# A change to a kernel

A Trainium2 kernel in Tile. Each change is traced through the code before it is run; then its result is given, and at the end why.

## The inputs

The reference program's inputs, by name, type and shape:

~~~text
x: float32 [8, 512, 256]
ctx_1024: float32 [8, 64, 256]
mask_BxSxS2_ik1: int32 [8, 512, 64]
L0_attn_W_q: float32 [256, 256]
L0_attn_W_k: float32 [256, 256]
L0_attn_W_v: float32 [256, 256]
L0_attn_W_o: float32 [256, 256]
L0_attn_W_down_kv: float32 [256, 64]
L0_attn_W_up_k: float32 [64, 256]
L0_attn_W_up_v: float32 [64, 256]
L0_ffn_W_exp: float32 [256, 1024]
L0_ffn_b_exp: float32 [1024]
L0_ffn_up_weights: float32 [10, 512, 2, 2]
L0_ffn_up_bias: float32 [1024]
L0_ffn_down_weights: float32 [10, 512, 2, 2]
L0_ffn_W_con: float32 [1024, 256]
L0_ffn_b_con: float32 [256]
L0_ffn_down_bias: float32 [256]
L1_attn_wq: float32 [1024, 256]
L1_attn_w_kv_down: float32 [128, 256]
L1_attn_w_k_up: float32 [1024, 128]
L1_attn_w_v_up: float32 [1024, 128]
L1_attn_wo: float32 [256, 1024]
L1_xattn_Wq1: float32 [256, 512]
L1_xattn_Wk1: float32 [256, 512]
L1_xattn_Wv1: float32 [256, 512]
L1_xattn_Wk2: float32 [256, 512]
L1_xattn_Wv2: float32 [256, 512]
L1_xattn_Wo: float32 [512, 256]
L1_xattn_bo: float32 [256]
L1_ffn_gamma: float32 [256]
L1_ffn_beta: float32 [256]
L1_ffn_router_w: float32 [8, 256]
L1_ffn_W1: float32 [8, 256, 1024]
L1_ffn_W2: float32 [8, 1024, 256]
~~~

## The kernel

This version passes the check below. Parts that the changes do not touch are left out, as marked.

~~~python
from contextlib import ExitStack, contextmanager
from functools import partial
import numpy as np
import concourse.bass as bass
import concourse.tile as tile
from concourse import mybir
from concourse._compat import with_exitstack
from concourse.masks import make_identity
F32 = mybir.dt.float32
I32 = mybir.dt.int32
AF = mybir.ActivationFunctionType
ALU = mybir.AluOpType
AX = mybir.AxisListType
PSUM = bass.MemoryType.PSUM
P = 128
S = 512
D = 256
S2 = 64
NT = S // P
KC = D // P
NEG = -1.0e30
LN_EPS = 1e-5
PE = mybir.EngineType.PE
ALL = {PE, mybir.EngineType.Activation, mybir.EngineType.DVE, mybir.EngineType.Pool}
SLOT = 2048
TILES = 2
def _pipeline(units, stages, later=None, pieces=1):
    units = list(units)
# ... lines 29 to 33 left out
        for _ in range(pieces):
# ... lines 35 to 39 left out
def decoder_kernel(ctx: ExitStack, tc: tile.TileContext, a: dict, out: bass.AP):
    nc = tc.nc
    NB = a["x"].shape[0]
    NE = a["mo_w1"].shape[0]
    REGION = NB * S
    ETILES = REGION // P
# ... lines 46 to 49 left out
    const = ctx.enter_context(tc.tile_pool(name="const", bufs=1))
    ring = ctx.enter_context(tc.tile_pool(name="ring", bufs=8))
    work = ctx.enter_context(tc.tile_pool(name="work", bufs=2))
    pp = {}
    @contextmanager
    def psum(name, s, t, o):
        pool_of = partial(tc.tile_pool, space=PSUM, reuse_waits="tile")
# ... lines 57 to 63 left out
    def phase(name):
        return tc.tile_pool(name=name, bufs=2, side="right", reuse_waits="tile")
    def slot(name):
        return ring.tile([P, SLOT], F32, tag="slot", name=name)
    def s_tile(name):
        return pp["s"].tile([P, 2, 512], F32, tag="s", name=name)
    def t_tile(name):
        return pp["t"].tile([P, 4, P], F32, tag="t", name=name)
    def o_tile(name):
        return pp["o"].tile([P, 512], F32, tag="o", name=name)
    def u_tile(name):
        return t_tile(name).rearrange("p i n -> p (i n)") if pp["one"] else o_tile(name)
    n_evac = [0]
    def evac(dst, src):
        n_evac[0] += 1
        if n_evac[0] % 2:
            dve.tensor_copy(dst, src)
        else:
            act.copy(dst, src)
    ident = const.tile([P, P], F32, name="ident")
    make_identity(nc, ident)
    mhalf = const.tile([P, NT], F32, name="mhalf")
# ... lines 86 to 97 left out
    xs = [const.tile([P, NT, D], F32, name=f"x{b}") for b in range(NB)]
# ... lines 99 to 147 left out
    def transposed(dst, src, width=D):
        for c in range(width // P):
            t = t_tile("tT")
# ... lines 151 to 153 left out
    def x_transposed(b):
        xT = work.tile([P, KC, S], F32, tag="xT", name="xT")
        transposed(xT, xs[b])
        return xT
    def norm_tiles():
        return [work.tile([P, NT, n], F32, tag=tag, name=tag) for tag, n in (("st", 6), ("mv", 2))]
    def statistics(norm, r, tiles):
        st, mv = norm
        for i in tiles:
            dve.bn_stats(st[:, i, :], r[:, i, :])
            dve.bn_aggr(mv[:, i, :], st[:, i, :])
# ... lines 165 to 169 left out
        ve = work.tile([P, NT], F32, tag="ve", name="ve")
        rs = work.tile([P, NT], F32, tag="rs", name="rs")
        dve.tensor_scalar(ve, mv[:, :, 1], LN_EPS, None, ALU.add)
        pool.tensor_tensor(rs, ve, mhalf, ALU.pow)
        def scaling(held=lambda instruction: instruction):
# ... lines 175 to 189 left out
    def r_tile():
        return work.tile([P, NT, D], F32, tag="r", name="r", bufs=1)
    def project_and_norm(b, lhs, w, n, plus, later=None):
        r = r_tile()
        def piece(i2):
            o = u_tile("o_out").rearrange("p (i n) -> p i n", i=2)
            for j in range(2):
                i = 2 * i2 + j
                for c in range(n):
                    pe.matmul(
                        o[:, j, :],
                        lhsT=lhs[:, c, i * P : (i + 1) * P],
                        rhs=w[:, c, :],
                        start=(c == 0),
                        stop=(c == n - 1),
                    )
            dve.tensor_tensor(r[:, 2 * i2 : 2 * i2 + 2, :], o, plus[:, 2 * i2 : 2 * i2 + 2, :], ALU.add)
            if i2 == NT // 2 - 1:
                normed(xs[b], r)
        for i2 in range(NT // 2):
            if later is None:
                piece(i2)
            else:
                later.append(partial(piece, i2))
    def p_tile(n=S, bufs=3):
        return ph.tile([P, 2, n], F32, tag="p", name="p", bufs=bufs)
    def pt_tile(bufs=2):
        return ph.tile([P, 2, NT, P], F32, tag="pt", name="pt", bufs=bufs)
    def col(name, n):
        return work.tile([P, n], F32, tag=name, name=name, bufs=4)
    def masked_softmax(s, p, m, n, scale, sums, at):
        nm = col("nm", 2)
        for j in range(2):
            dve.tensor_tensor_reduce(
                out=p[:, j, 0:n],
                in0=s[:, j, 0:n],
                in1=m,
                scale=-scale,
                scalar=3.0e38,
                op0=ALU.add,
                op1=ALU.min,
                accum_out=nm[:, j : j + 1],
            )
        for j in range(2):
            act.activation(
                p[:, j, 0:n], p[:, j, 0:n], AF.Exp,
                bias=nm[:, j : j + 1], scale=-1.0, accum_out=sums[:, at + j : at + j + 1],
            )
    def probs_transposed(p, pt, n):
        for j in range(2):
            t = t_tile("tP")
# ... lines 241 to 243 left out
    def butterfly_ops(bfly, bias_row, ahead=4):
# ... lines 245 to 275 left out
        waiting, coefs, last = [], 0, None
        for fetch, run, mult in stages():
            waiting.append((fetch and fetch(), run, mult))
            coefs += fetch is not None
            while coefs == ahead:
                w, run, mult = waiting.pop(0)
# ... lines 282 to 285 left out
        for w, run, mult in waiting:
# ... lines 287 to 289 left out
    live = {}
    def nothing(*_):
        pass
    def l0_prepare(b):
        def turn(c):
            if c == 0:
                live["xT", b] = work.tile([P, KC, S], F32, tag="xT", name="xT")
            t = t_tile("tT")
            for i in range(NT):
                pe.transpose(t[:, i, :], xs[b][:, i, c * P : (c + 1) * P], ident)
            act.copy(live["xT", b][:, c, :], t.rearrange("p i n -> p (i n)"))
        def latent():
            xT = live["xT", b]
            latT = work.tile([P, S], F32, tag="lat", name="lat")
            o = t_tile("o_lat").rearrange("p i n -> p (i n)")
            for k in range(KC):
                pe.matmul(o, lhsT=wlat[:, k, :], rhs=xT[:, k, :], start=(k == 0), stop=(k == KC - 1))
            act.copy(latT, o)
            live["lat", b] = latT
        def values(half):
            latT = live["lat", b]
# ... lines 311 to 327 left out
        act.activation(k, s, AF.Identity, bias=aug)
# ... lines 329 to 344 left out
    def l0_maxima(b, g, i):
# ... lines 346 to 348 left out
        pairs = [s_tile("s_sc") for _ in range(2)]
# ... lines 350 to 352 left out
        def most(heads):
            for h in heads:
                dve.tensor_tensor_reduce(
# ... lines 356 to 358 left out
                    scale=1.0,
# ... lines 360 to 362 left out
                    accum_out=mx[:, i, h : h + 1],
                )
        def diagonals():
            for h in range(4):
                dve.tensor_scalar(
# ... lines 368 to 373 left out
                    accum_out=unread[:, h : h + 1],
# ... lines 375 to 395 left out
        live[name, b, g] = t
    def l0_probs(b, g, kt):
# ... lines 398 to 401 left out
        heads = [(s2[h // 2][:, h % 2, :], h, slice(32 * h, 32 * h + 32)) for h in range(4)]
# ... lines 403 to 411 left out
        for s in s2:
            pt = ph.tile([P, 2, S], F32, tag="pt", name="pt", bufs=2)
# ... lines 414 to 452 left out
    def l0_output(b):
        made = {}
        def turn(c):
            if c == 0:
                if b == NB - 1:
                    made["aT"] = work.tile([P, KC, S], F32, tag="xT", name="aT")
                else:
                    made["aT"] = ph.tile([P, KC, S], F32, tag="aT", name="aT", bufs=1)
            aT = made["aT"]
            t = t_tile("tT")
            for i in range(NT):
                pe.transpose(t[:, i, :], live["att", b][:, i, c * P : (c + 1) * P], ident)
            act.copy(aT[:, c, :], t.rearrange("p i n -> p (i n)"))
        def product(i2):
            if i2 == 0:
                made["r"], made["norm"] = r_tile(), norm_tiles()
            aT, r = made["aT"], made["r"]
            o = t_tile("o_out").rearrange("p (j i) n -> p j (i n)", j=2)
            for j in range(2):
                i = 2 * i2 + j
                for c in range(KC):
                    pe.matmul(
                        o[:, j, :], lhsT=aT[:, c, i * P : (i + 1) * P], rhs=wo0[:, c, :], start=(c == 0), stop=(c == KC - 1)
                    )
            dve.tensor_tensor(r[:, 2 * i2 : 2 * i2 + 2, :], o, xs[b][:, 2 * i2 : 2 * i2 + 2, :], ALU.add)
            if b == NB - 1:
                statistics(made["norm"], r, (2 * i2, 2 * i2 + 1))
                if i2 == 1:
                    normed(xs[b], r, on_act=True, then=ends, norm=made["norm"])
        def scaled_parts():
# ... lines 483 to 492 left out
            ve = work.tile([P, NT], F32, tag="ve", name="ve")
            rs = work.tile([P, NT], F32, tag="rs", name="rs")
# ... lines 495 to 503 left out
    with tc.tile_pool(name="bfly", bufs=1, side="right") as bfly, phase("l0_self") as ph, psum("a", 3, 1, 1):
# ... lines 505 to 514 left out
        units = [(b, g) for b in range(NB) for g in range(4)]
# ... lines 516 to 518 left out
        with tc.manual_schedule(engines=ALL):
            turn0, turn1, latent, values0, values1 = l0_prepare(0)
# ... lines 521 to 547 left out
            output, parts = None, iter(())
            for n, (b, g) in enumerate(units):
# ... lines 550 to 552 left out
                ahead = units[n + 3] if n + 3 < len(units) else None
                after = units[n + 1] if n + 1 < len(units) else None
                if g == 0:
                    before = l0_prepare(b + 1) if b + 1 < NB else [nothing] * 5
                turn0, turn1, latent, values0, values1 = before
                turned0, turned1, product0, product1, scaled_parts = output or [nothing] * 4 + [None]
# ... lines 559 to 586 left out
                for kt in range(NT):
                    rest = l0_maxima(*maxima.pop(0)) if maxima else [nothing, nothing]
# ... lines 589 to 613 left out
                    if kt == 2 and n and g == 0:
                        output = l0_output(b - 1)
# ... lines 616 to 633 left out
    wqT = slot("wqT").rearrange("p (c n) -> p c n", c=KC)
    kd_ku = slot("kd_ku")
    wkdT = kd_ku[:, 0:256].rearrange("p (c n) -> p c n", c=KC)
    wkuT = kd_ku[:, 256:1280]
    wvuT = slot("vu")[:, 0:1024]
    tabs = slot("tabs")
    cs = tabs[:, 0:1024].rearrange("p (t n) -> p t n", t=2)
    causal = tabs[:, 1024:1536]
    def weights_of_layer_1():
# ... lines 643 to 649 left out
        sp.dma_start(out=causal, in_=a["causal"])
    def turned_x(b, xT=None):
        if xT is None:
            xT = work.tile([P, KC, S], F32, tag="xT", name="xT")
        for c in range(KC):
            t = t_tile("tT")
            for i in range(NT):
                pe.transpose(t[:, i, :], xs[b][:, i, c * P : (c + 1) * P], ident)
            act.copy(xT[:, c, :], t.rearrange("p i n -> p (i n)"))
        return xT
    def l0x_keys(b):
        bd = ph.tile([P, KC, 8, S2], F32, tag="bd", name="bd")
        for c in range(KC):
            pool.tensor_tensor(
                bd[:, c],
                ctxT[:, c, b * S2 : (b + 1) * S2].unsqueeze(1).to_broadcast([P, 8, S2]),
                hmask.unsqueeze(2).to_broadcast([P, 8, S2]),
# ... lines 667 to 670 left out
        bias = ph.tile([P, NT, S2], F32, tag="bias", name="bias")
        dve.tensor_scalar(bias, mi, 1.0, 4.0e9, ALU.subtract, ALU.mult)
        live["bd", b], live["bias", b] = bd, bias
    def l0x_scores(b, i):
        xT, bd, bias = live["xT", b], live["bd", b], live["bias", b]
        if i == 0:
            live["sums", b] = ph.tile([P, NT, 16], F32, tag="sums", name="sums")
        ss = [s_tile("s_xs") for _ in range(2)]
        for c in range(KC):
            for r in range(4):
                quarter = slice(32 * r, 32 * r + 32)
                pe.matmul(
                    ss[r // 2][:, r % 2, c * P : (c + 1) * P],
                    lhsT=xT[quarter, c, i * P : (i + 1) * P],
# ... lines 685 to 689 left out
        mx = col("mx16", 16)
        for j, s in enumerate(ss):
            dve.tensor_tensor(
                p[:, 8 * j : 8 * j + 8].rearrange("p (r h) k -> p r h k", r=2),
                s[:, :, 0 : 2 * P].rearrange("p r (h k) -> p r h k", k=S2),
                bias[:, i, :].unsqueeze(1).unsqueeze(1).to_broadcast([P, 2, 4, S2]),
# ... lines 696 to 698 left out
        pool.tensor_tensor(p, p, mx.unsqueeze(2).to_broadcast([P, 16, S2]), ALU.subtract)
        live["p", b, i] = p
    def l0x_exps(b, i):
        act.activation(live["p", b, i], live["p", b, i], AF.Exp, scale=0.25)
    def l0x_sums(b, i):
        dve.tensor_reduce(live["sums", b][:, i, :], live["p", b, i], AX.X, ALU.add)
    def l0x_transposes(b, i):
        pf = live.pop(("p", b, i)).rearrange("p h k -> p (h k)")
        if i == 0:
            live["pt", b] = ph.tile([P, 8, S], F32, tag="pt", name="pt", bufs=1)
        pt = live["pt", b]
        for c in range(2):
            t = t_tile("tP")
            for h in range(4):
                pe.transpose(t[:, h, :], pf[:, (4 * c + h) * P : (4 * c + h + 1) * P], ident)
            act.copy(pt[:, 4 * c : 4 * c + 4, i * P : (i + 1) * P], t)
    def l0x_values(b):
        pt = live.pop(("pt", b))
        s = s_tile("s_xpv")
        for c in range(KC):
            for r in range(4):
                pe.matmul(
                    s[32 * r : 32 * r + 32, c, :],
                    lhsT=v2[b % 2][:, 4 * c + r, :],
                    rhs=pt[:, 2 * r + c, :],
# ... lines 724 to 727 left out
        for c in range(KC):
            act.copy(oT[:, c, :], s[:, c, :])
        live["oT", b] = oT
        if b + 2 < NB:
            l0x_context(b + 2)
    def l0x_context(b):
        for j in range(2):
            sp.dma_start(
                out=v2[b % 2][64 * j : 64 * (j + 1), :, 16 * j : 16 * (j + 1)],
                in_=a["ctx"][b * S2 : (b + 1) * S2, :].rearrange("k (h two n) -> k h two n", two=2, n=16)[:, :, j, :],
            )
    def l0x_back(b):
        oT, sums = live.pop(("oT", b)), live.pop(("sums", b))
        rsum = ph.tile([P, NT, 16], F32, tag="rsum16", name="rsum16")
        for i in range(NT):
            dve.reciprocal(
                rsum[:, i, :].rearrange("p (c r e) -> p c r e", c=KC, r=4),
                sums[:, i, :].rearrange("p (r c e) -> p c r e", c=KC, r=4),
            )
        rx = ph.tile([P, NT, D], F32, tag="rx", name="rx", bufs=1)
        for i2 in range(2):
            t = t_tile("tO")
            for j in range(2):
                i = 2 * i2 + j
                for c in range(KC):
                    pe.transpose(t[:, 2 * j + c, :], oT[:, c, i * P : (i + 1) * P], ident)
            two = slice(2 * i2, 2 * i2 + 2)
            dve.tensor_tensor(
                rx[:, two, :].rearrange("p i (h n) -> p (i h) n", n=16),
                t.rearrange("p i (h n) -> p (i h) n", n=16),
                rsum[:, two, :].rearrange("p i h -> p (i h)").unsqueeze(2).to_broadcast([P, 32, 16]),
                ALU.mult,
            )
            (pool if b else dve).tensor_tensor(rx[:, two, :], rx[:, two, :], xs[b][:, two, :], ALU.add)
        normed(xs[b], rx, on_act=True, then=backs)
    pieces, backs, ends, pluses = [], [], [], []
    def ffn(b):
        xT = turned_x(b, ph.tile([P, KC, S], F32, tag="xF", name="xF", bufs=1))
        made = {}
        def up(f):
            s = o_tile("s_h") if f % 2 else t_tile("s_h").rearrange("p i n -> p (i n)")
            for c in range(KC):
                pe.matmul(
                    s,
                    lhsT=wup[:, c, f * P : (f + 1) * P],
                    rhs=xT[:, c, :],
# ... lines 774 to 776 left out
            act.activation(gates[f], s, AF.Gelu, bias=upb[:, f : f + 1])
        def plus():
            made["xb"] = work.tile([P, NT, D], F32, tag="att", name="xb")
            pool.tensor_tensor(made["xb"], xs[b], dnb.unsqueeze(1).to_broadcast([P, NT, D]), ALU.add)
        def down(n):
            if n == 0:
                made["r"] = r_tile()
            xb, r = made["xb"], made["r"]
            i, half = n // 2, n % 2
            i2, j = i // 2, i % 2
            if j == 0 and half == 0:
                made["o"] = (t_tile("o_out").rearrange("p i n -> p (i n)") if i2 else o_tile("o_out")).rearrange(
                    "p (i n) -> p i n", i=2
                )
            for f in range(4 * half, 4 * half + 4):
                pe.matmul(
                    made["o"][:, j, :],
# ... lines 794 to 800 left out
            two = slice(2 * i2, 2 * i2 + 2)
            dve.tensor_tensor(r[:, two, :], made["o"], xb[:, two, :], ALU.add)
            if i2 == 1:
                normed(xs[b], r, on_act=True, then=ends)
        pluses.append(plus)
        pieces.extend(partial(up, f) for f in range(8))
        pieces.extend(partial(down, n) for n in range(2 * NT))
    with phase("l0_context_ffn") as ph, tc.manual_schedule(engines=ALL):
# ... lines 809 to 813 left out
        live["xT", 0] = turned_x(0)
# ... lines 815 to 818 left out
        def wdn_piece(f):
            t = t_tile("tW")
            for j in range(4):
                pe.transpose(t[:, j, :], wdnT[:, j % 2, (f + j // 2) * P : (f + j // 2 + 1) * P], ident)
            act.copy(wdn[:, f : f + 2, :].rearrange("p f n -> p (f n)"), t.rearrange("p j n -> p (j n)"))
        steps_ = [(b, i) for b in range(NB) for i in range(NT)]
        turn0, turn1, product0, product1, _ = unfinished
        def some(n):
            for _ in range(n):
                if pieces:
                    pieces.pop(0)()
        def run(queue):
            if queue:
                queue.pop(0)()
        for n, aside in enumerate((None, turn0, turn1, product0)):
# ... lines 834 to 837 left out
        for n in range(NT):
            l0x_sums(*steps_[n])
            l0x_transposes(*steps_[n])
        l0x_keys(1)
        live["xT", 1] = turned_x(1)
        l0x_values(0)
        for f in range(0, 8, 2):
            wdn_piece(f)
        l0x_scores(*steps_[NT])
        l0x_back(0)
        product1()
        l0x_exps(*steps_[NT])
        run(backs)
        ffn(0)
        run(pluses)
        for n in range(NT + 1, len(steps_) + 3):
            b, i = n // NT, n % NT
            early = b == 1 or n == 2 * NT
            if i == 2 and b > 1:
                run(backs)
            if n < len(steps_):
                l0x_scores(b, i)
            if n <= len(steps_):
                l0x_sums(*steps_[n - 1])
                l0x_transposes(*steps_[n - 1])
            if i == 1:
                run(ends)
            if i == 1 and b > 1:
                l0x_back(b - 1)
            some(2)
            if i == 0:
                l0x_values(b - 1)
            if n < len(steps_):
                l0x_exps(b, i)
            if i == 2 and b + 1 < NB:
                live["xT", b + 1] = turned_x(b + 1)
            some(1 if early else 2)
            if i == 0 and b + 1 < NB:
                l0x_keys(b + 1)
            elif i == 1 and b == 1:
                l0x_keys(b + 1)
            if i == 3:
                run(pluses)
            if i == 2 and b > 1:
                ffn(b - 1)
        run(pluses)
        run(ends)
        while pieces:
            run(pieces)
        run(ends)
    turned = slot("turned").rearrange("p (two j n) -> p two j n", two=2, j=2)
    woT1 = slot("woT1").rearrange("p (c n) -> p c n", c=8)
    sp.dma_start(out=woT1, in_=rows(a["at_woT"]))
    def big_tile(name, bufs=1):
        return ph.tile([P, 8, S], F32, tag="big", name=name, bufs=bufs)
    dram = ctx.enter_context(tc.tile_pool(name="dram", bufs=1, space=bass.MemoryType.DRAM))
    rows_in = dram.tile([NE * REGION, ROW], F32, name="rows_in")
    total = dram.tile([NB * S + P, D], F32, name="total")
    keep = ctx.enter_context(tc.tile_pool(name="routing", bufs=1))
    inumbers = keep.tile([P, NB * NT + NE], I32, name="inumbers")
    numbers = keep.tile([P, NB * NT + NE], F32, name="numbers")
    tokens_at = keep.tile([P, NB * NT + 1], F32, name="tokens_at")
    pool.iota(inumbers[:, 0 : NB * NT + 1], pattern=[[P, NB * NT + 1]], base=0, channel_multiplier=1)
    dve.tensor_copy(tokens_at, inumbers[:, 0 : NB * NT + 1])
    zero = keep.tile([P, ROW], F32, name="zero")
    pool.memset(zero, 0.0)
    dve.tensor_copy(zero[:, D + NE : D + NE + 1], tokens_at[:, NB * NT : NB * NT + 1])
# ... lines 905 to 985 stand in the diff
    def l1_transposes(b, c, m):
# ... lines 987 to 1009 stand in the diff
            n = 0
            for k, block in enumerate(l1_blocks(m)):
                cols = slice(block[0][0] * P, (block[-1][0] + 1) * P)
                for j in range(2):
                    pe.matmul(
                        o[64 * j : 64 * (j + 1), cols],
                        lhsT=v[:, k, 64 * j : 64 * (j + 1)],
                        rhs=pt[:, j, n : n + len(block), :].rearrange("p k n -> p (k n)"),
                        start=(k == 0),
# ... lines 1019 to 1056 stand in the diff
    wq1 = q1_k1[:, 0:1024].rearrange("p (c n) -> p c n", c=KC)
    wk1 = q1_k1[:, 1024:2048].rearrange("p (c n) -> p c n", c=KC)
    wv1 = v1_k2[:, 0:1024].rearrange("p (c n) -> p c n", c=KC)
    wk2 = v1_k2[:, 1024:2048].rearrange("p (c n) -> p c n", c=KC)
    wv2 = v2_o[:, 0:1024].rearrange("p (c n) -> p c n", c=KC)
    wo1 = v2_o[:, 1024:2048].rearrange("p (c n) -> p c n", c=4)
    for dst, name in ((wk2, "xa_wk2"), (wv2, "xa_wv2"), (wq1, "xa_wq1"), (wk1, "xa_wk1"), (wv1, "xa_wv1"), (wo1, "xa_wo")):
        sp.dma_start(out=dst, in_=rows(a[name]))
    NC2 = NB * S2
    HALF = (S + S2) // 2
    k2 = slot("k2").rearrange("p (c n) -> p c n", c=4)
    pts = [[slot("pt").rearrange("p (k n) -> p k n", k=NT) for _ in range(2)] for _ in range(2)]
    for c in range(4):
        o = u_tile("o_k2")
        for kc in range(KC):
            pe.matmul(
                o[:, 0:NC2],
                lhsT=wk2[:, kc, c * P : (c + 1) * P],
                rhs=ctxT[:, kc, :],
                start=(kc == 0),
                stop=(kc == KC - 1),
            )
        evac(k2[:, c, 0:NC2], o[:, 0:NC2])
    def l1x_context_values(b):
        o = t_tile("o_v2").rearrange("p i n -> p (i n)")
        for kc in range(KC):
            pe.matmul(o, lhsT=ctxT[:, kc, b * S2 : (b + 2) * S2], rhs=wv2[:, kc, :], start=(kc == 0), stop=(kc == KC - 1))
        both = work.tile([P, S], F32, tag="lat", name="both")
        act.copy(both, o)
        for n in range(2):
            vx = vxs[(b + n) % 4]
            for j in range(2):
                heads = [t.rearrange("p (h two n) -> p h two n", two=2, n=S2)[:, :, j, :] for t in (vx, both)]
                sp.dma_start(out=heads[0][S2 * j : S2 * (j + 1)], in_=heads[1][S2 * n : S2 * (n + 1)])
    def l1x_share(b):
        live["xT", b] = work.tile([P, KC, S], F32, tag="xT", name="xT")
        for c in range(KC):
            t = t_tile("tT")
            for i in range(NT):
                pe.transpose(t[:, i, :], xs[b][:, i, c * P : (c + 1) * P], ident)
            act.copy(live["xT", b][:, c, :], t.rearrange("p i n -> p (i n)"))
    def l1x_project(b, c, what):
        xT = live["xT", b]
        cols = slice(c * P, (c + 1) * P)
        o = o_tile("o_qkv")
        if what < 2:
            for kc in range(KC):
                pe.matmul(o, lhsT=(wq1, wk1)[what][:, kc, cols], rhs=xT[:, kc, :], start=(kc == 0), stop=(kc == KC - 1))
        if what == 0:
            q = ph.tile([P, S], F32, tag="q", name="q")
            act.mul(q, o, 0.125)
            live["q", b, c] = q
        elif what == 1:
            k = ph.tile([P, S + 2 * S2], F32, tag="k", name="k")
            act.copy(k[:, S2 : S2 + S], o)
            for h, at in ((0, S2 + S), (64, 0)):
                dve.tensor_copy(k[h : h + 64, at : at + S2], k2[h : h + 64, c, b * S2 : (b + 1) * S2])
            live["k", b, c] = k
        else:
            for j in range(NT):
                for kc in range(KC):
                    pe.matmul(
                        o[:, j * P : (j + 1) * P],
                        lhsT=xT[:, kc, j * P : (j + 1) * P],
                        rhs=wv1[:, kc, cols],
                        start=(kc == 0),
                        stop=(kc == KC - 1),
                    )
            v = ph.tile([P, NT, P], F32, tag="vc", name="vc", bufs=3)
            act.copy(v.rearrange("p j n -> p (j n)"), o)
            live["v", b, c] = v
    def l1x_scores(b, c, i):
        q, k = live["q", b, c], live["k", b, c]
        p = p_tile(S + S2, bufs=4)
        sums = col("sums", 4)
        nm = col("nm", 2)
        ss = [s_tile("s_sc")[:, :, 0:HALF] for _ in range(2)]
        for t in range(2):
            for j, s in enumerate(ss):
                h = 64 * j
                at = S2 * (1 - j) + HALF * t
                pe.matmul(
                    s[:, t, :], lhsT=q[h : h + 64, i * P : (i + 1) * P], rhs=k[h : h + 64, at : at + HALF], start=True, stop=True
                )
        for j, s in enumerate(ss):
            dve.tensor_reduce(nm[:, j : j + 1], s, AX.XY, ALU.max, negate=True)
        live["s", b, c, i] = ss, p, sums, nm
    def l1x_exps(b, c, i):
        ss, p, sums, nm = live.pop(("s", b, c, i))
        for j, s in enumerate(ss):
            act.activation(
                p[:, j, :].rearrange("p (t n) -> p t n", t=2), s, AF.Exp, bias=nm[:, j : j + 1], accum_out=sums[:, j : j + 1]
            )
        live["p", b, c, i] = p, sums
    def l1x_scaling(b, c, i):
        p, sums = live["p", b, c, i]
        scaled(p, sums, S + S2)
    def l1x_transposes(b, c, i, meanwhile):
        p, _ = live.pop(("p", b, c, i))
        p = p.rearrange("p j n -> p (j n)")
        if i == 0:
            live["pt", b, c] = pts[c % 2], ph.tile([P, S], F32, tag="pt2", name="pt2")
        pt, pt2 = live["pt", b, c]
        t = t_tile("tP2")[:, 0, :]
        pe.transpose(t, p[:, S : S + P], ident)
        act.copy(pt2[:, i * P : (i + 1) * P], t)
        meanwhile()
        for j, copy in ((0, dve.tensor_copy), (1, act.copy)):
            t = t_tile("tP")
            for k in range(NT):
                pe.transpose(t[:, k, :], p[:, (S + P) * j + k * P : (S + P) * j + (k + 1) * P], ident)
            copy(pt[j][:, :, i * P : (i + 1) * P], t)
    def l1x_values(b, c):
        o = o_tile("o_pv")
        pt, pt2 = live.pop(("pt", b, c))
        v, vx = live.pop(("v", b, c)), vxs[b % 4]
        for k in range(NT):
            for j in range(2):
                pe.matmul(
                    o[64 * j : 64 * (j + 1)], lhsT=v[:, k, 64 * j : 64 * (j + 1)], rhs=pt[j][:, k, :], start=(k == 0), stop=False
# ... lines 1177 to 1180 left out
        if c == 0:
            live["aT", b] = big_tile("aT")
        act.copy(live["aT", b][:, c, :], o)
    def l1x_out(b):
        made = {}
        def halves_of(dst, src, norm, two):
            st, mv = norm
            for i in range(2 * two, 2 * two + 2):
                dve.bn_stats(st[:, i, :], src[:, i, :])
                dve.bn_aggr(mv[:, i, :], st[:, i, :])
            if two:
                ve, rs = [work.tile([P, NT], F32, tag=n, name=n) for n in ("ve", "rs")]
                dve.tensor_scalar(ve, mv[:, :, 1], LN_EPS, None, ALU.add)
                pool.tensor_tensor(rs, ve, mhalf, ALU.pow)
                return rs
        def fresh():
            return work.tile([P, NT, 6], F32, tag="st", name="st"), work.tile([P, NT, 2], F32, tag="mv", name="mv")
        def scale(dst, src, norm, rs, two):
            for i in range(2 * two, 2 * two + 2):
                dve.tensor_scalar(dst[:, i, :], src[:, i, :], norm[1][:, i, 0:1], rs[:, i : i + 1], ALU.subtract, ALU.mult)
        def plus():
            made["xb"], made["norm"] = work.tile([P, NT, D], F32, tag="att", name="xb"), fresh()
            pool.tensor_tensor(made["xb"], xs[b], bo1.unsqueeze(1).to_broadcast([P, NT, D]), ALU.add)
        def product(i2):
            if i2 == 0:
                made["r"] = r_tile()
            aT, r = live["aT", b], made["r"]
            o = t_tile("o_out").rearrange("p (i m) n -> p i (m n)", i=2)
            for j in range(2):
                i = 2 * i2 + j
                for c in range(4):
                    pe.matmul(o[:, j, :], lhsT=aT[:, c, i * P : (i + 1) * P], rhs=wo1[:, c, :], start=(c == 0), stop=(c == 3))
            two = slice(2 * i2, 2 * i2 + 2)
            dve.tensor_tensor(r[:, two, :], o, made["xb"][:, two, :], ALU.add)
            made["rs"] = halves_of(xs[b], r, made["norm"], i2)
        def first_scaling(two):
            scale(xs[b], made["r"], made["norm"], made["rs"], two)
            if two == 0:
                made["norm2"] = fresh()
            made["rs2"] = halves_of(None, xs[b], made["norm2"], two)
        def second_scaling(two):
            if two == 0:
                live["z", b] = keep.tile([P, NT, ROW], F32, tag="zr", name="z")
            z = live["z", b]
            scale(z[:, :, 0:D], xs[b], made["norm2"], made["rs2"], two)
            if two == 1:
                dve.tensor_scalar(xs[b], xs[b], 2.0, None, ALU.mult)
                sp.dma_start(out=total[b * S : (b + 1) * S, :].rearrange("(i p) d -> p i d", p=P), in_=xs[b])
        return [plus] + [partial(f, n) for f in (product, first_scaling, second_scaling) for n in range(2)]
# ... lines 1230 to 1249 left out
    def e_tile(name):
        return work.tile([P, NT, NE], F32, tag=name, name=name, bufs=1)
    def e_col(name):
        return work.tile([P, NT], F32, tag=name, name=name, bufs=1)
    def over_e(c):
        return c.unsqueeze(2).to_broadcast([P, NT, NE])
    def over_i(c):
        return c.unsqueeze(1).to_broadcast([P, NT, NE])
    def route_transposes(b):
        z = live["z", b]
        xnT = work.tile([P, KC, S], F32, tag="xT", name="xnT")
        for c in range(KC):
            t = t_tile("tZ")
            for i in range(NT):
                pe.transpose(t[:, i, :], z[:, i, c * P : (c + 1) * P], ident)
            act.activation(
# ... lines 1266 to 1268 left out
                bias=gb[:, 1, c : c + 1],
                scale=gb[:, 0, c : c + 1],
            )
        live["xnT", b] = xnT
    def route_odds(b):
        xnT = live.pop(("xnT", b))
        o = u_tile("o_r")[:, 0 : NT * NE].rearrange("p (i e) -> p i e", e=NE)
# ... lines 1276 to 1286 left out
        dve.tensor_tensor(pr, o, over_e(top), ALU.subtract)
        act.activation(pr, pr, AF.Exp, scale=1.0 / 1.5)
# ... lines 1289 to 1302 left out
    def route_picks(b):
        pr = live["pr", b]
        rest = e_tile("rest")
        picks = [greatest(e_tile("pick0"), pr)]
        live["picks", b] = picks, rest
        dve.scalar_tensor_tensor(rest, picks[0], -2.0, pr, ALU.mult, ALU.add)
    def route_seconds(b):
        pr, (picks, rest) = live.pop(("pr", b)), live.pop(("picks", b))
        picks.append(greatest(e_tile("pick1"), rest))
# ... lines 1312 to 1321 left out
        tiles = picked.rearrange("p i e -> p (i e)")
# ... lines 1323 to 1346 left out
    def passed(dst, c, less, every, op):
        at = steps[:, 0 : ETILES : every]
# ... lines 1349 to 1391 left out
    LATE = DOUBLES - EARLY
# ... lines 1393 to 1404 left out
    def late_blocks():
        tiles, pairs, cum, more = e_vec("tiles"), e_vec("pairs"), e_vec("cum2"), e_vec("more")
# ... lines 1407 to 1422 left out
        order, singles = [], list(range(LATE, n - 1))
# ... lines 1424 to 1430 left out
    def moe_load(n, into):
        at, _, size = where[n]
# ... lines 1433 to 1443 left out
    def moe_pre(n):
# ... lines 1445 to 1448 left out
        for c in range(KC):
            for i in range(size):
                pe.transpose(t[:, size * c + i, :], xr[:, i, c * P : (c + 1) * P], ident)
            act.activation(
# ... lines 1453 to 1455 left out
                bias=gb[:, 1, c : c + 1],
                scale=gb[:, 0, c : c + 1],
            )
        live["xnT", n] = xnT
    def moe_up(n):
        size = where[n][2]
        _, w1, _, _ = live["load", n]
# ... lines 1463 to 1480 left out
    def moe_down(n):
        _, mine, size = where[n]
        h = live.pop(("h", n))
        xr, _, w2, cells = live.pop(("load", n))
# ... lines 1485 to 1515 left out
    with phase("l1_context") as ph, tc.manual_schedule(engines=ALL):
# ... lines 1517 to 1523 left out
        for what in range(3):
            l1x_project(0, 0, what)
        for n in range(len(steps_) + NT):
# ... lines 1527 to 1540 left out
            elif n >= NT:
                pb, pc = steps_[n - NT][:2]
                l1x_values(pb, pc)
                if pc == 3 and pb < NB - 1:
# ... lines 1545 to 1548 left out
                    ats = list(range(len(after)))
                    if pb == NB - 2:
                        ats = [0, 1, 2, 3, 3, 4, 4, 5, 6, 7, 7, 8, 9, 10, 11]
# ... lines 1552 to 1580 left out
    ph = ctx.enter_context(phase("l1_experts"))
# ... lines 1582 to 1588 left out
    halves = [h for _ in range(NB // 2) for h in slot("last").rearrange("p (b i d) -> b p i d", b=2, i=NT)]
# ... lines 1590 to 1593 left out
        normed(y, halves[b], on_act=True)
        act.dma_start(out=out[b].rearrange("(p i) d -> p i d", p=P), in_=y)
def _shape_constants():
# ... lines 1597 to 1606 left out
    causal = np.zeros((P, S), f)
# ... lines 1608 to 1673 left out
~~~

## The check

Each version is built for the chip and then run in the instruction-level simulator with its race detector on. The run must end, and the outputs must be finite and agree with the reference within bounds. A version can fail by a data race, a semaphore race, a deadlock, NaN or inf, wrong values, a read of memory that it has not written, or a refusal by the build. The simulator fills memory that was never written with NaN and refuses most reads of bytes that still belong to an earlier tile. Tile gives a tile its slot at its first write; tiles of one tag take their slots in the order in which the code first writes them, while other ready work may be reordered; a deadlock over slots is found when the kernel is built.

## Change 1, to the kernel above

~~~diff
--- before.py
+++ after.py
@@ -905,81 +905,111 @@
     fills = rows_in.rearrange("(n r p) d -> n p r d", p=P, r=NT)
     for n in range(NE * REGION // (NT * P)):
         sp.dma_start(out=fills[n], in_=zero.unsqueeze(1).to_broadcast([P, NT, ROW]))
-    def l1_prepare(b, c):
-        cols = slice(c * P, (c + 1) * P)
-        def turn():
-            live["xT", b] = x_transposed(b)
-        def latent():
-            xT = live["xT", b]
-            latT = work.tile([P, S], F32, tag="lat", name="lat")
-            o = u_tile("o_lat")
-            for k in range(KC):
-                pe.matmul(o, lhsT=wkdT[:, k, :], rhs=xT[:, k, :], start=(k == 0), stop=(k == KC - 1))
-            evac(latT, o)
-            live["lat", b] = latT
-        def q_and_k():
-            xT, latT = live["xT", b], live["lat", b]
-            s = s_tile("s_q")
-            for kc in range(KC):
-                pe.matmul(s[:, 0, :], lhsT=wqT[:, kc, cols], rhs=xT[:, kc, :], start=(kc == 0), stop=(kc == KC - 1))
-            pe.matmul(s[:, 1, :], lhsT=wkuT[:, cols], rhs=latT, start=True, stop=True)
-            qk = ph.tile([P, 2, S], F32, tag="qk", name="qk", bufs=3)
-            other = turned[:, c % 2]
-            dve.tensor_tensor(qk, s, cs[:, 0, :].unsqueeze(1).to_broadcast([P, 2, S]), ALU.mult)
-            dve.tensor_tensor(other, s, cs[:, 1, :].unsqueeze(1).to_broadcast([P, 2, S]), ALU.mult)
-            for h in range(0, P, 32):
-                g = h ^ 32
-                pool.dma_start(out=qk[h : h + 32], in_=other[g : g + 32], accum_op=ALU.add)
-            live["qk", b, c] = qk
-        def v():
-            latT = live["lat", b]
-            t = t_tile("t_v")
-            for j in range(NT):
-                pe.matmul(t[:, j, :], lhsT=latT[:, j * P : (j + 1) * P], rhs=wvuT[:, cols], start=True, stop=True)
-            v = ph.tile([P, NT, P], F32, tag="vc", name="vc", bufs=3)
-            act.copy(v, t)
-            qk = live.pop(("qk", b, c))
-            live["qkv", b, c] = qk[:, 0, :], qk[:, 1, :], v
-        return ([turn, latent] if c == 0 else []) + [q_and_k, v]
+    def l1_turn(b, c):
+        if c == 0:
+            live["xT", b] = work.tile([P, KC, S], F32, tag="xT", name="xT")
+        t = t_tile("tT")
+        for i in range(NT):
+            pe.transpose(t[:, i, :], xs[b][:, i, c * P : (c + 1) * P], ident)
+        act.copy(live["xT", b][:, c, :], t.rearrange("p i n -> p (i n)"))
+    def l1_latent(b):
+        xT = live["xT", b]
+        latT = work.tile([P, S], F32, tag="lat", name="lat")
+        o = t_tile("o_lat").rearrange("p i n -> p (i n)")
+        for k in range(KC):
+            pe.matmul(o, lhsT=wkdT[:, k, :], rhs=xT[:, k, :], start=(k == 0), stop=(k == KC - 1))
+        act.copy(latT, o)
+        live["lat", b] = latT
+    def l1_query(b, c):
+        s = live["qk_of", b, c] = s_tile("s_q")
+        for kc in range(KC):
+            pe.matmul(
+                s[:, 0, :],
+                lhsT=wqT[:, kc, c * P : (c + 1) * P],
+                rhs=live["xT", b][:, kc, :],
+                start=(kc == 0),
+                stop=(kc == KC - 1),
+            )
+    def l1_key(b, c):
+        s = live["qk_of", b, c]
+        pe.matmul(s[:, 1, :], lhsT=wkuT[:, c * P : (c + 1) * P], rhs=live["lat", b], start=True, stop=True)
+    def l1_rope(b, c):
+        s = live.pop(("qk_of", b, c))
+        qk = ph.tile([P, 2, S], F32, tag="qk", name="qk")
+        other = turned[:, c % 2]
+        dve.tensor_tensor(other, s, cs[:, 1, :].unsqueeze(1).to_broadcast([P, 2, S]), ALU.mult)
+        dve.tensor_tensor(qk, s, cs[:, 0, :].unsqueeze(1).to_broadcast([P, 2, S]), ALU.mult)
+        for h in range(0, P, 32):
+            g = h ^ 32
+            pool.dma_start(out=qk[h : h + 32], in_=other[g : g + 32], accum_op=ALU.add)
+        live["qk", b, c] = qk
+    def l1_v(b, c):
+        latT = live["lat", b]
+        t = t_tile("t_v")
+        for j in range(NT):
+            pe.matmul(
+                t[:, j, :], lhsT=latT[:, j * P : (j + 1) * P], rhs=wvuT[:, c * P : (c + 1) * P], start=True, stop=True
+            )
+        v = ph.tile([P, NT, P], F32, tag="vc", name="vc")
+        act.copy(v, t)
+        live["v", b, c] = v
     units = [(b, c) for b in range(NB) for c in range(8)]
-    pieces_of = {u: l1_prepare(*u) for u in units}
     GROUPS = ((0, 1), (2,), (3,))
+    BEHIND = (1, 2, 0)
+    TILES_OF = [(m, i) for m in range(3) for i in GROUPS[m]]
     def scaled(p, sums, n):
         rsum = col("rsum", 4)
         dve.reciprocal(rsum[:, 0:2], sums[:, 0:2])
         for j in range(2):
             dve.tensor_scalar(p[:, j, 0:n], p[:, j, 0:n], rsum[:, j : j + 1], None, ALU.mult)
-    put_off = []
-    def l1_scores(b, c, m):
-        q, k, _ = live["qkv", b, c]
-        s = s_tile("s_sc")
-        width = sum(i + 1 for i in GROUPS[m]) * P
-        p = ph.tile([P, 2, width], F32, tag=f"p{m}", name="p")
-        sums = col("sums", 4)
-        at = 0
-        for i in GROUPS[m]:
-            n = (i + 1) * P
-            for j in range(2):
-                h = 64 * j
-                pe.matmul(
-                    s[:, j, at : at + n],
-                    lhsT=q[h : h + 64, i * P : (i + 1) * P],
-                    rhs=k[h : h + 64, 0:n],
-                    start=True,
-                    stop=True,
-                )
-            at += n
-        at = 0
-        for g, i in enumerate(GROUPS[m]):
-            n = (i + 1) * P
-            masked_softmax(
-                s[:, :, at : at + n], p[:, :, at : at + n], causal[:, S - n : S], n, 1.0 / 8.0, sums, 2 * g
-            )
-            scaled(p[:, :, at : at + n], sums[:, 2 * g : 2 * g + 2], n)
-            at += n
-        live["p", b, c, m] = p
+    def starts(m):
+        return [sum(k + 1 for k in GROUPS[m] if k < i) * P for i in GROUPS[m]]
+    def l1_scores(b, c):
+        qk = live["qk", b, c]
+        for m in range(3):
+            if m == 0:
+                ss = [t_tile("s_sc").rearrange("p i n -> p (i n)") for _ in range(2)]
+            else:
+                s = s_tile("s_sc")
+                ss = [s[:, j, :] for j in range(2)]
+            p = live["p", b, c, m] = ph.tile([P, 2, sum(i + 1 for i in GROUPS[m]) * P], F32, tag=f"p{m}", name="p")
+            for i, at in zip(GROUPS[m], starts(m)):
+                n = (i + 1) * P
+                for j in range(2):
+                    h = 64 * j
+                    pe.matmul(
+                        ss[j][:, at : at + n],
+                        lhsT=qk[h : h + 64, 0, i * P : (i + 1) * P],
+                        rhs=qk[h : h + 64, 1, 0:n],
+                        start=True,
+                        stop=True,
+                    )
+                live["s", b, c, i] = [s[:, at : at + n] for s in ss], p[:, :, at : at + n], col("sums", 2), col("nm", 2)
+        del live["qk", b, c]
+    def l1_maxima(b, c, i):
+        ss, p, _, nm = live["s", b, c, i]
+        for j in range(2):
+            dve.tensor_tensor_reduce(
+                out=p[:, j, :],
+                in0=ss[j],
+                in1=causal[:, S - (i + 1) * P : S],
+                scale=-1.0 / 8.0,
+                scalar=3.0e38,
+                op0=ALU.add,
+                op1=ALU.min,
+                accum_out=nm[:, j : j + 1],
+            )
+    def l1_exps(b, c, i, heads=(0, 1)):
+        _, p, sums, nm = live["s", b, c, i]
+        for j in heads:
+            act.activation(
+                p[:, j, :], p[:, j, :], AF.Exp, bias=nm[:, j : j + 1], scale=-1.0, accum_out=sums[:, j : j + 1]
+            )
+    def l1_scaling(b, c, i):
+        _, p, sums, _ = live.pop(("s", b, c, i))
+        scaled(p, sums, (i + 1) * P)
     def l1_blocks(m):
-        ats = [sum(j + 1 for j in GROUPS[m] if j < i) for i in GROUPS[m]]
+        ats = [at // P for at in starts(m)]
         return [
             [(i, at + k) for i, at in zip(GROUPS[m], ats) if k <= i] for k in range(GROUPS[m][-1] + 1)
         ]
@@ -987,23 +1017,14 @@
         p = live.pop(("p", b, c, m))
         pt = pt_tile(bufs=3)
         order = [at for block in l1_blocks(m) for _, at in block]
-        for j in range(2):
-            t = t_tile("tP")
+        ts = [t_tile("tP") for _ in range(2)]
+        for j, t in enumerate(ts):
             for n, at in enumerate(order):
                 pe.transpose(t[:, n, :], p[:, j, at * P : (at + 1) * P], ident)
-            act.copy(pt[:, j, 0 : len(order), :], t[:, 0 : len(order), :])
         live["pt", b, c, m] = pt
-    def out_done(b, c, o, w, n, plus, then=None):
-        if c == 0:
-            live["aT", b] = big_tile("aT")
-        aT = live["aT", b]
-        evac(aT[:, c, :], o)
-        if c == n - 1:
-            project_and_norm(b, aT, w, n, plus(), put_off)
-            if then:
-                then(b)
+        return [partial(act.copy, pt[:, j, 0 : len(order), :], t[:, 0 : len(order), :]) for j, t in enumerate(ts)]
     def l1_values(b, c):
-        _, _, v = live.pop(("qkv", b, c))
+        v = live.pop(("v", b, c))
         o = o_tile("o_pv")
         for m in BEHIND:
             pt = live.pop(("pt", b, c, m))
@@ -1019,38 +1040,114 @@
                         stop=(k == GROUPS[m][-1]),
                     )
                 n += len(block)
-        out_done(b, c, o, woT1, 8, lambda: xs[b])
-    BEHIND = (1, 2, 0)
-    with phase("l1_self") as ph, tc.manual_schedule(engines={PE}):
-        for u, what in ((0, 0), (0, 0), (0, 0), (0, 0), (1, 0)):
-            pieces_of[units[u]].pop(what)()
-        for at in range(len(units) + 1):
-            this = units[at] if at < len(units) else None
-            before = units[at - 1] if at else None
+        if c == 0:
+            live["aT", b] = big_tile("aT")
+        return partial(act.copy, live["aT", b][:, c, :], o)
+    def l1_out(b):
+        made = {}
+        def product(i2):
+            if i2 == 0:
+                made["r"], made["norm"] = r_tile(), norm_tiles()
+            aT = live["aT", b]
+            o = t_tile("o_out").rearrange("p (j i) n -> p j (i n)", j=2)
+            for j in range(2):
+                i = 2 * i2 + j
+                for c in range(8):
+                    pe.matmul(o[:, j, :], lhsT=aT[:, c, i * P : (i + 1) * P], rhs=woT1[:, c, :], start=(c == 0), stop=(c == 7))
+            made["o"] = o
+        def added(i2):
+            two = slice(2 * i2, 2 * i2 + 2)
+            dve.tensor_tensor(made["r"][:, two, :], made["o"], xs[b][:, two, :], ALU.add)
+            statistics(made["norm"], made["r"], (2 * i2, 2 * i2 + 1))
+            if i2 == 1:
+                ve, rs = [work.tile([P, NT], F32, tag=n, name=n) for n in ("ve", "rs")]
+                dve.tensor_scalar(ve, made["norm"][1][:, :, 1], LN_EPS, None, ALU.add)
+                pool.tensor_tensor(rs, ve, mhalf, ALU.pow)
+                made["rs"] = rs
+        def scale(i2):
+            for i in (2 * i2, 2 * i2 + 1):
+                dve.tensor_scalar(
+                    xs[b][:, i, :],
+                    made["r"][:, i, :],
+                    made["norm"][1][:, i, 0:1],
+                    made["rs"][:, i : i + 1],
+                    ALU.subtract,
+                    ALU.mult,
+                )
+        return [
+            (partial(product, 0), partial(added, 0)),
+            (partial(product, 1), partial(added, 1)),
+            (nothing, partial(scale, 0)),
+            (nothing, partial(scale, 1)),
+        ]
+    with phase("l1_self") as ph, tc.manual_schedule(engines=ALL):
+        for c in range(KC):
+            l1_turn(0, c)
+        l1_latent(0)
+        for u in units[:2]:
+            l1_query(*u)
+            l1_key(*u)
+            l1_rope(*u)
+        output, kept = [], nothing
+        for n in range(len(units) + 1):
+            this = units[n] if n < len(units) else None
+            behind = units[n - 1] if n else None
+            ahead = units[n + 2] if n + 2 < len(units) else None
+            over = this and this[1] == 5 and this[0] + 1 < NB
+            product, rest = output.pop(0) if output else (nothing, nothing)
+            copies = [nothing, nothing]
             if this:
-                b, c = this
-                shared = pieces_of[b + 1, 0] if c == 5 and b + 1 < NB else []
-                l1_scores(*this, 1)
-                l1_scores(*this, 2)
-                if shared:
-                    shared.pop(0)()
-                if at + 1 < len(units):
-                    pieces_of[units[at + 1]].pop()()
-                if at + 2 < len(units):
-                    pieces_of[units[at + 2]].pop(-2)()
-            if before:
-                for m in BEHIND:
-                    l1_transposes(*before, m)
+                l1_scores(*this)
+            kept()
             if this:
-                if shared:
-                    shared.pop(0)()
-                if put_off:
-                    put_off.pop(0)()
-                l1_scores(*this, 0)
-            if before:
-                l1_values(*before)
-        while put_off:
-            put_off.pop(0)()
+                l1_maxima(*this, 0)
+                l1_exps(*this, 0)
+                l1_maxima(*this, 1)
+                l1_exps(*this, 1)
+                l1_maxima(*this, 2)
+                l1_exps(*this, 2, (0,))
+            if behind:
+                copies = l1_transposes(*behind, 1)
+            copies[0]()
+            if this:
+                l1_maxima(*this, 3)
+                l1_exps(*this, 2, (1,))
+            copies[1]()
+            if over:
+                for c in range(KC):
+                    l1_turn(this[0] + 1, c)
+            if ahead:
+                l1_query(*ahead)
+            if this:
+                l1_exps(*this, 3)
+                l1_scaling(*this, 0)
+                l1_scaling(*this, 1)
+            if over:
+                l1_latent(this[0] + 1)
+            if ahead:
+                l1_key(*ahead)
+            if this:
+                l1_scaling(*this, 2)
+            if behind:
+                for copy in l1_transposes(*behind, 2):
+                    copy()
+            if ahead:
+                l1_rope(*ahead)
+            if this:
+                l1_v(*this)
+                l1_scaling(*this, 3)
+            product()
+            if behind:
+                for copy in l1_transposes(*behind, 0):
+                    copy()
+                kept = l1_values(*behind)
+                if behind[1] == 7:
+                    output = l1_out(behind[0])
+            rest()
+        kept()
+        for product, rest in output:
+            product()
+            rest()
     q1_k1 = slot("q1_k1")
     v1_k2 = slot("v1_k2")
     v2_o = slot("v2_o")
~~~

### Trace

1. The hunks, in order.
 - Preparation: `l1_prepare` splits into `l1_turn`, `l1_latent`, `l1_query`, `l1_key`, `l1_rope`, `l1_v`. Tags touched are `xT`, `lat`, PSUM `t` and `s`, `qk` (3 bufs to the phase's 2), `vc` (3 to 2). `other` is now written before `qk`.
 - Scores: `l1_scores` covers all m, using two `t` tiles for m=0 and one `s` tile each for m=1 and m=2. `l1_maxima`, `l1_exps` and `l1_scaling` are separate. Tags are `p0..p2`, `sums`, `nm`.
 - Transposes: both `tP` tiles are written first, and the two ACT copies are returned.
 - Values: `out_done` goes. The copy of `o` into `aT` is returned as a partial. `l1_out` gives four (product, rest) pairs.
 - Loop: `manual_schedule` goes from `{PE}` to `ALL`; `kept` and `output` carry work into later trips.

2. Shapes of the scores. `starts(0)` is [0, 128], so m=0 covers columns 0:128 and 128:384 of a 512-column `t` tile. m=1 uses 384 and m=2 uses 512 columns of one bank of an `s` tile. Every matmul is a group of one with `start=True`, so a cleared bit spoils no sum; the Trainium skill's PSUM page says `first_mm` clears bits, not data. The causal slice `S - (i + 1) * P : S` has width n, as before.

3. Does `qk` with 2 buffers hold? Units 0 and 1 are made before the loop. Trip n reads `qk` of unit n in `l1_scores` and writes unit n+2 in `l1_rope`, later in the code. The slot it takes is freed by earlier PE reads. `vc`: trip n writes v(n) while v(n-1) lives until `l1_values(*behind)` of the same trip; v(n+1) comes after that. Two suffice.

4. `p0..p2` have two slots: trip n writes unit n while unit n-1 is transposed; trip n+1 reuses n-1's slot. `nm` and `sums` have four slots and four tiles per unit, with scalings in the trip that wrote them. `lat` and `xT`: at c=5, batch b+1 is made beside batch b. At c=6, `ahead` is (b+1, 0) and finds both names. No missing name.

5. The half-filled `s_q` tile: `l1_query` writes bank 0 and `l1_key` bank 1, with `l1_rope` reading after. In the next trip m=1 reuses a slot freed by an earlier maximum, m=2 one freed by the rope. With two `s` slots that order works.

6. The operands. `tensor_tensor_reduce` takes one PSUM input (`ss[j]`) and `causal` in SBUF, so it keeps to the one PSUM tensor input VectorE allows. The copies out of PSUM are on ACT. `pool.dma_start` with `accum_op` stays on GpSimd, where the Trainium skill's DMA page puts accumulation. Nothing illegal appears.

7. `o_out` is held across two `tP` tiles: `product()` writes it, `rest()` frees it after `l1_transposes(*behind, 0)`. Can PE stick here? `added` is on DVE, with nothing between on DVE that needs those transposes, so DVE can reach it while PE waits. That one is harmless even with two `t` slots.

8. Now `aT`. `big_tile(name, bufs=1)` gives tag `big` one slot. Who writes the next batch's `aT` first, and who reads the old one last? Run trips around the first batch boundary (8 units per batch).
 - n=8: this=(1,0), behind=(0,7). `kept = l1_values(0,7)` and `output = l1_out(0)`. The pair for this trip was fetched earlier and is `nothing`.
 - n=9: `output.pop(0)` gives product(0). `kept()` issues the copy of aT(0), c=7. product(0) reads aT(0). Then `l1_values(1,0)` meets `if c == 0` and makes aT(1); `kept` becomes its copy.
 - n=10: the pop gives product(1). Early in the trip `kept()` puts on ACT the first write of aT(1). Near the end `product()` puts on PE the last read of aT(0), `lhsT=aT[:, c, i * P : (i + 1) * P]` for i=2,3 and all c.

9. So ACT's copy in trip 10 waits for the one slot, freed only by PE's product(1) of trip 10. Can PE get there without ACT? ACT is in `ALL`, whose order is the code's, so every ACT instruction after `kept()` waits behind that copy: the exps, both copies of `l1_transposes(*behind, 1)`, those of `l1_transposes(*behind, 2)`, the copy in `l1_v` and those of `l1_transposes(*behind, 0)`.

10. PE in trip 10, in its fixed order, after the scores (whose two `t` tiles DVE frees through `l1_maxima`):
 - transposes m=1: two `t` tiles, freed by `copies[0]` and `copies[1]` on ACT.
 - query and key.
 - transposes m=2: two more, freed by ACT.
 - `l1_v`: one more, freed by `act.copy(v, t)`.
 - product(1): one more for `o_out`.
 That is six `t` tiles with no release while ACT is stopped.

11. The pool sizes of this phase are in left-out lines, but do they matter? PSUM has 8 banks per partition. Six `t` tiles take 6, one `o` tile takes 1, and even one `s` tile of [P, 2, 512] F32 takes 2: 9 banks. No allocation lets PE reach product(1). PE waits for an ACT copy of `tP`; that copy sits behind the aT(1) copy; that waits for PE's product(1). The circle is closed.

12. Could the slot wait be narrower than a whole tile? The copy writes aT[:, 0, :], all 512 columns, and product(1) reads c=0 at columns 256:512. The bytes overlap, so a finer wait does not help. Could the scheduler reorder? PE and ACT are both in `ALL`. In the version before, only PE was fixed and `evac` could move among ACT's other work, so this order did not bind ACT.

13. The remaining places. The end drains `kept()` and then `output` for the last batch, with no later aT after it. `made["rs"]` is set in `added(1)` before the `scale` entries. Batch index 1 exists, since `l0x_keys(1)` and `turned_x(1)` are called unconditionally, so the boundary is met.

14. Ranking: steps 2 to 7 close. The slot cycle of steps 8 to 12 follows on every schedule that keeps the engines' written order, and it precedes any numeric result. The forecast is a deadlock over the single `big` slot, expected to be found when the kernel is built.

Verdict before the run: it deadlocks (chance of passing: 4 in 100).

### Result

The version deadlocked.

~~~text
DeadlockException: Deadlock detected!
Tile q1_k1_18309 (needed by I-18314, InstDMACopy from kernel.py::1161) is waiting for a slot of tag 'slot' of pool 'ring' (bufs=8); all of that tag's slots are held by kd_ku_6956, tabs_6958, turned_9436, v1_k2_18310, v2_o_18311, vu_6957, woT1_9437, wqT_6955.
Tile aT_10826 (needed by I-10855, InstTensorCopy from kernel.py::1101) is waiting for a slot of tag 'big' of pool 'l1_self' (bufs=1); all of that tag's slots are held by aT_9763.
Tile tP_10901 (needed by I-10906, InstMatmult from kernel.py::1023) is waiting for a slot of tag 't' of pool 'ps_tb' (bufs=3); all of that tag's slots are held by tP_10868, tP_10869, tP_10900.
If the tiles on a line above must be live at the same time, raise bufs= for their tag or give some of them another tag.
  line 1767, in kernel: with tile.TileContext(nc) as tc:
~~~

## Trying a fix

Steps 8 to 10 found this: aT_10826 waits for the one `big` slot held by aT_9763, and tP_10901 waits behind it with all three `t` slots held. The first column block's copy must follow `product()`. A second `big` buffer would cost 16 KiB per partition.

~~~diff
--- before.py
+++ after.py
@@ -1099,5 +1099,7 @@
             if this:
                 l1_scores(*this)
-            kept()
+            put_back = behind and behind[1] == 1
+            if not put_back:
+                kept()
             if this:
                 l1_maxima(*this, 0)
@@ -1138,4 +1140,6 @@
                 l1_scaling(*this, 3)
             product()
+            if put_back:
+                kept()
             if behind:
                 for copy in l1_transposes(*behind, 0):
~~~

The `o` tile is held longer, but its next writer, `l1_values(*behind)`, comes after the copy. `o_out` and two `tP` tiles fill exactly three `t` slots, which DVE and ACT free. No space is added; a second fault hidden so far is the main risk. Chance of passing: 85 in 100.

The patched version passed the check.

The run confirms the moved `kept()` in simulation; the patched version was not run on a chip. It cures the fault: PE no longer needs a later ACT copy to reach the last read of the old `aT`. In trip 2 no old `aT` exists, so that delay adds order for nothing. It gives up copying block 0 and freeing `o` early.

## Why change 1 failed

The deciding rule comes from the code and the message: a single-slot tag is held until its tile's last access, here a read, and inside the region of `manual_schedule(engines=ALL)` a stalled write on a listed engine stops everything written behind it in the region on that engine. Before the change only PE was fixed, so the `evac` write could wait without stopping other ACT or DVE work. The `ring` line of the message is a consequence.

On a chip. The build stops while the instructions are being ordered, so no program exists and nothing reaches a chip.

The trace in hindsight. The verdict was right. Steps 8 to 10 hold and decided it, and step 10's count of six `t` tiles stands: two, two, one and one.

The result gives the size left open in step 11, `bufs=3`, so PE stops at the fourth of the six. Step 11's bank sum had already made the finding independent of that size. Step 5's "With two `s` slots" rests on a left-out line, and the message does not list that tag. The message also shows that a second `aT` is reached, as step 13 argued. The patched version still fixes the order of all the engines in `ALL` and passes, so with ACT's order fixed, moving that one copy is enough to break the cycle.

To carry over. When a change fixes the order of more engines, list for each tag whose slots are all in use the old tile's last access and the new tile's first write in each engine's order. Check whether the engine of that last access needs, before it, a slot or a result that the stalled engine gives only after that write.
